# A change to a kernel

A Trainium2 kernel in Tile for eight cores. Each change is traced through the code before it is run; then its result is given, and at the end why.

## The inputs

From the reference program:

~~~python
kernel_name = 'mk_xattn_ffn_d1_seqx_r4_9c4b88'
~~~

The reference program's inputs, by name, type and shape, before any split over the cores:

~~~text
x: bfloat16 [2, 1024, 256]
ctx_1024: bfloat16 [2, 77, 256]
L0_xattn_q_w: bfloat16 [256, 256]
L0_xattn_q_b: bfloat16 [256]
L0_xattn_kv_w: bfloat16 [512, 256]
L0_xattn_kv_b: bfloat16 [512]
L0_xattn_qn_w: bfloat16 [16]
L0_xattn_qn_b: bfloat16 [16]
L0_xattn_kn_w: bfloat16 [16]
L0_xattn_kn_b: bfloat16 [16]
L0_xattn_out_w: bfloat16 [256, 256]
L0_xattn_out_b: bfloat16 [256]
L0_ffn_gate_w: bfloat16 [256, 8]
L0_ffn_w1: bfloat16 [8, 256, 1024]
L0_ffn_b1: bfloat16 [8, 1024]
L0_ffn_w2: bfloat16 [8, 1024, 256]
L0_ffn_b2: bfloat16 [8, 256]
~~~

## The kernel

This version passes the check below. Parts that the changes do not touch are left out, as marked.

~~~python
import numpy as np
import ml_dtypes
import concourse.bass as bass
import concourse.tile as tile
from concourse import mybir
from concourse.dve_ops import TENSOR_SCALAR_MUL_SAT as COPY
from concourse.libnrt import get_dma_mask_from_physical
from concourse.replica_groups import PhysicalAddress, logical_to_physical_core_id
BF = mybir.dt.bfloat16
F16 = mybir.dt.float16
F32 = mybir.dt.float32
U32 = mybir.dt.uint32
I32 = mybir.dt.int32
AF = mybir.ActivationFunctionType
ALU = mybir.AluOpType
AX = mybir.AxisListType
ENG = mybir.EngineType
H, HD, S2, D, F, E = 16, 16, 77, 256, 1024, 8
NF = F // 128
NS = 512
CAP = 256
WHY = "top-2 picks of 256 tokens: a count is in 1..256 after the clamp, an offset in 0..512"
def input_shard_spec():
    return {
        "x": ("core_a", ("core_b", "hbm"), None),
        "ctx_1024": ("core_a", None, None),
    }
def _consts():
    ident = np.eye(128, dtype=np.float32)
    g = np.arange(128) // HD
    cmat = ident - (g[:, None] == g[None, :]) / HD
    i = np.arange(128)
    utri = (i[:, None] < i[None, :]).astype(np.float32)
    mask = g[:, None] == np.arange(8)[None, :]
    early = np.concatenate([ident, cmat], 1).astype(ml_dtypes.bfloat16)
    late = np.concatenate([utri, mask], 1).astype(ml_dtypes.bfloat16)
    return early, late
def _rope():
    inv = 1.0 / 10000.0 ** (np.arange(0, HD, 2, dtype=np.float64) / HD)
    tab = np.zeros((8, 128, 2, 2, HD), np.float32)
    for r in range(8):
        pos = (r % 4) * 256 + 2 * np.arange(128)[:, None] + np.arange(2)[None]
        ang = (pos[..., None].astype(np.float32) * inv.astype(np.float32)).astype(np.float64)
        tab[r, :, 0, :, 0::2] = tab[r, :, 0, :, 1::2] = np.cos(ang) * 0.25
        tab[r, :, 1, :, 0::2] = -np.sin(ang) * 0.25
        tab[r, :, 1, :, 1::2] = np.sin(ang) * 0.25
    return tab.reshape(8 * 128, 4 * HD)
def kernel(tc, ins, outs):
# ... lines 49 to 56 left out
    with (
        tc.tile_pool(name="w", bufs=1) as W,
        tc.tile_pool(name="wk", bufs=2) as K,
        tc.tile_pool(name="ps", bufs=6, space=bass.MemoryType.PSUM) as P,
    ):
        x = W.tile([128, 2, D], BF, name="x")
        ctx = W.tile([S2, D], BF, name="ctx")
        kvw = W.tile([128, 4, D], BF, name="kvw")
        qw = W.tile([128, 2, D], BF, name="qw")
        ow = W.tile([128, 2, D], BF, name="ow")
        ce = W.tile([128, 256], BF, name="ce")
        cl = W.tile([128, 128 + 8], BF, name="cl")
        iota = W.tile([128, NS], F16, name="iota")
        rope = W.tile([128, 2, 2, HD], F32, name="rope")
        nrow = W.tile([1, 4, HD], BF, name="nrow")
        qb = W.tile([128, 2], BF, name="qb")
        kvb = W.tile([128, 2], BF, name="kvb")
        obc = W.tile([128, 2], BF, name="obc")
        vb = W.tile([1, D], BF, name="vb")
        ob = W.tile([1, D], BF, name="ob")
        gw = W.tile([128, 2, E], BF, name="gw")
        b1r = W.tile([128, 128], BF, name="b1r")
        b2 = W.tile([E, D], BF, name="b2")
        w1 = [W.tile([128, 2, F], BF, name=f"w1_{e}") for e in range(E)]
        w2 = [W.tile([128, NF, D], BF, name=f"w2_{e}") for e in range(E)]
# ... lines 82 to 109 left out
        ident, cmat = ce[:, 0:128], ce[:, 128:256]
        utri = cl[:, 0:128]
        kmask = W.tile([128, 8, S2], BF, name="kmask")
        R2 = range(2)
        def bank(shape, dt=F32, tag="p", bufs=None, name="pt"):
            return P.tile(shape, dt, tag=tag, name=name, **({"bufs": bufs} if bufs else {}))
        hv = lambda ap: ap.rearrange("p (h d) -> p h d", h=H)
        def rstd(dst, src, epscol, scale=1.0):
            nc.scalar.activation(out=dst, in_=src, func=AF.Ln, bias=epscol, scale=scale)
            nc.scalar.activation(out=dst, in_=dst, func=AF.Exp, scale=-0.5)
        def hilo(dst, src):
            nc.vector.tensor_copy(out=dst[..., 0, :], in_=src)
            nc.vector.tensor_tensor(out=dst[..., 1, :], in0=src, in1=dst[..., 0, :], op=ALU.subtract)
        ones = W.tile([128, 128], BF, name="ones")
        c256 = W.tile([128, 128], BF, name="c256")
        eps = W.tile([128, 2], F32, name="eps")
        kpad = W.tile([S2, H, 32], BF, name="kpad")
        vaug = W.tile([S2, H, 17], BF, name="vaug")
        qpad = [W.tile([128, H, 32], BF, name=f"qpad{t}") for t in R2]
        sel = W.tile([128, 2, E, CAP], BF, name="sel")
        yT = W.tile([128, 2, NS + CAP], BF, name="yT")
        landing = W.tile([128, 8, 2, D], BF, name="landing")
        iota8 = W.tile([128, E], U32, name="iota8")
        clamp = W.tile([1, 2, E], F32, name="clamp")
        xn = W.tile([128, 2, D], BF, name="xn")
        mv1 = W.tile([128, 2, 2], F32, name="mv1")
        rs1 = W.tile([128, 2], F32, name="rs1")
        qwT = W.tile([128, 2, D], BF, name="qwT")
        owT = W.tile([128, 2, D], BF, name="owT")
        kwT = W.tile([128, 2, D], BF, name="kwT")
        vwT = W.tile([128, 2, D], BF, name="vwT")
        ctxT = W.tile([128, 2, S2], BF, name="ctxT")
        xnT = [W.tile([128, 2, 128], BF, name=f"xnT{t}") for t in R2]
        xT = [W.tile([128, 2, 128], BF, name=f"xT{t}") for t in R2]
        nw = W.tile([128, 4, HD], BF, name="nw")
        qbr = W.tile([1, D], BF, name="qbr")
        kbr = W.tile([1, D], BF, name="kbr")
        def wT(src, dst, rhs, eng):
            ps = bank([128, 2, 2, 128])
            for ch in R2:
                for o in R2:
                    nc.tensor.matmul(ps[:, ch, o, :], lhsT=src[:, o, ch * 128 : ch * 128 + 128], rhs=rhs, start=True, stop=True)
            eng(out=dst[:], in_=ps[:].rearrange("p c o n -> p c (o n)"))
        def tr2(src, dst, eng):
            ps = bank([128, 2, 128], BF)
            for ch in R2:
                nc.tensor.transpose(ps[:, ch, :], src(ch), ident)
            eng(out=dst[:], in_=ps[:])
        junk = W.tile([128, 512], BF, name="junk")
        vcopy, acopy = nc.vector.tensor_copy, nc.scalar.copy
# ... lines 160 to 162 left out
        with tc.manual_schedule(engines={ENG.PE, ENG.DVE, ENG.Activation, ENG.Pool}):
# ... lines 164 to 173 left out
            nc.vector.memset(qpad[0][:], 0.0)
            nc.vector.memset(qpad[1][:], 0.0)
            acc = [bank([128, 512], tag="acc", bufs=2, name=f"acc{t}") for t in R2]
            accd = [acc[t][:, 0:D] for t in R2]
            def warm(n, to=acc[0], cols=512):
                for _ in range(n):
                    nc.tensor.matmul(to[:, 0:cols], lhsT=ones[:], rhs=junk[:, 0:cols], start=True, stop=True, skip_group_check=True)
            warm(7)
            for t in R2:
                st = K.tile([128, 6], F32, name="st")
                nc.vector.bn_stats(out=st[:], in_=x[:, t, :])
                nc.vector.bn_aggr(out=mv1[:, t, :], in_=st[:])
                rstd(rs1[:, t : t + 1], mv1[:, t, 1:2], eps[:, 0:1])
# ... lines 187 to 192 left out
            acopy(out=ctxT[:], in_=ps[:, :, 0:S2])
            def centred_row(b, dst):
                ps = bank([1, D])
                for o in R2:
                    nc.tensor.matmul(ps[:, o * 128 : o * 128 + 128], lhsT=b[:, o : o + 1], rhs=cmat, start=True, stop=True)
                acopy(out=dst[:], in_=ps[:])
# ... lines 199 to 202 left out
            for t in R2:
                q = bank([128, D])
                qps.append(q)
                for ch in R2:
                    nc.tensor.matmul(q[:], lhsT=xnT[t][:, ch, :], rhs=qwT[:, ch, :], start=ch == 0, stop=False)
                nc.tensor.matmul(q[:], lhsT=ones[0:1, :], rhs=qbr[:], start=False, stop=True)
            wT(kvw[:, 0:2], kwT, cmat, acopy)
            centred_row(kvb, kbr)
            kps = bank([S2, D])
            for ch in R2:
                nc.tensor.matmul(kps[:], lhsT=ctxT[:, ch, :], rhs=kwT[:, ch, :], start=ch == 0, stop=False)
            nc.tensor.matmul(kps[:], lhsT=ones[0:1, 0:S2], rhs=kbr[:], start=False, stop=True)
            nps = bank([128, 4, HD])
            nc.tensor.matmul(nps[:], lhsT=ones[0:1, :], rhs=nrow[:], start=True, stop=True)
            vcopy(out=nw[:], in_=nps[:])
            def square(src, n, name):
                sq = W.tile([n, D], F32, name=name)
                nc.scalar.activation(out=sq[:], in_=src, func=AF.Square)
                return sq
            def headsum(sq, n, name):
                ms = W.tile([n, H], F32, name=name)
                nc.vector.reduce_sum(out=ms[:], in_=sq[:].rearrange("p (h d) -> p h d", h=H), axis=AX.X)
                return ms
            def headrs(ms, n, name):
                rs = W.tile([n, H], F32, name=name)
                rstd(rs[:], ms[:], eps[0:n, 1:2], 1.0 / HD)
                return rs
            for t in R2:
                nc.tensor.matmul(accd[t], lhsT=ident, rhs=x[:, t, :], start=True, stop=False, skip_group_check=True)
            tabA = W.tile([128, 2, HD], BF, name="tabA")
            tabB = W.tile([128, 2, HD], BF, name="tabB")
            tabR = W.tile([128, 2, HD], BF, name="tabR")
            tmpR = W.tile([128, 2, HD], F32, name="tmpR")
            tmpS = W.tile([128, 2, HD], F32, name="tmpS")
            nsw = W.tile([128, 2, HD], BF, name="nsw")
# ... lines 238 to 247 left out
            kt = W.tile([S2, H, HD], BF, name="kt")
            kc = W.tile([S2, H, HD], BF, name="kc")
            hk = lambda ap: ap.unsqueeze(1).to_broadcast([S2, H, HD])
            hb = lambda ap: ap.unsqueeze(1).to_broadcast([128, H, HD])
            qc = [W.tile([128, H, HD], BF, name=f"qc{t}") for t in R2]
            qsb = [W.tile([128, H, HD], BF, name=f"qsb{t}") for t in R2]
            qsw = [W.tile([128, H, HD], BF, name=f"qsw{t}") for t in R2]
            t1 = [W.tile([128, H, HD], BF, name=f"t1{t}") for t in R2]
            t2 = [W.tile([128, H, HD], BF, name=f"t2{t}") for t in R2]
            qrs = [None, None]
            def q_in(t):
                q = qps[t]
                acopy(out=qsb[t][:], in_=hv(q[:]))
                q4 = q[:].rearrange("p (h i two) -> p h i two", h=H, two=2)
                s4 = qsw[t][:].rearrange("p h (i two) -> p h i two", two=2)
                for s in R2:
                    acopy(out=s4[:, :, :, s], in_=q4[:, :, :, 1 - s])
            def q_rope(t):
                nc.vector.tensor_tensor(out=t1[t][:], in0=qsb[t][:], in1=hb(tabA[:, t, :]), op=ALU.mult)
                nc.vector.tensor_tensor(out=t2[t][:], in0=qsw[t][:], in1=hb(tabB[:, t, :]), op=ALU.mult)
                nc.vector.tensor_add(out=t1[t][:], in0=t1[t][:], in1=t2[t][:])
            def q_out(t):
                nc.vector.tensor_tensor(out=t1[t][:], in0=t1[t][:], in1=qrs[t][:].unsqueeze(2).to_broadcast([128, H, HD]), op=ALU.mult)
                nc.vector.tensor_tensor(out=qc[t][:], in0=t1[t][:], in1=hb(tabR[:, t, :]), op=ALU.add)
                nc.gpsimd.tensor_copy(out=qpad[t][:, :, 0:HD], in_=qc[t][:])
            q0sq = square(qps[0][:], 128, "q0sq")
            q0m = headsum(q0sq, 128, "q0m")
            q1sq = square(qps[1][:], 128, "q1sq")
            q_in(0)
            ksq = square(kps[:], S2, "ksq")
            q1m = headsum(q1sq, 128, "q1m")
            km = headsum(ksq, S2, "km")
            qrs[0] = headrs(q0m, 128, "q0r")
            krs = headrs(km, S2, "kr")
            q_rope(0)
            nc.vector.tensor_tensor(out=kt[:], in0=hv(kps[:]), in1=krs[:].unsqueeze(2).to_broadcast([S2, H, HD]), op=ALU.mult)
            nc.vector.tensor_tensor(out=kt[:], in0=kt[:], in1=hk(nw[0:S2, 0, :]), op=ALU.mult)
            nc.vector.tensor_tensor(out=kc[:], in0=kt[:], in1=hk(nw[0:S2, 1, :]), op=ALU.add)
            nc.gpsimd.tensor_copy(out=kpad[:, :, 0:HD], in_=kc[:])
            q_in(1)
            kT = W.tile([128, 2, S2], BF, name="kT")
            kbd = [W.tile([128, 8, S2], BF, name=f"kbd{hh}") for hh in R2]
            kTp = W.tile([128, 4, S2], BF, name="kTp")
            ps = bank([128, 2, S2 + 1], BF)
            for hh in R2:
                nc.tensor.transpose(ps[:, hh, 0:S2], kc[:, 8 * hh : 8 * hh + 8, :], ident[0:S2, 0:S2])
            acopy(out=kT[:], in_=ps[:, :, 0:S2])
            tr2(lambda ch: x[:, 0, ch * 128 : ch * 128 + 128], xT[0], acopy)
            tr2(lambda ch: x[:, 1, ch * 128 : ch * 128 + 128], xT[1], acopy)
            qrs[1] = headrs(q1m, 128, "q1r")
            nc.gpsimd.tensor_tensor(out=kbd[1][:], in0=kmask[:], in1=kT[:, 1, :].unsqueeze(1).to_broadcast([128, 8, S2]), op=ALU.mult)
            q_out(0)
            nc.vector.tensor_tensor(out=kbd[0][:], in0=kmask[:], in1=kT[:, 0, :].unsqueeze(1).to_broadcast([128, 8, S2]), op=ALU.mult)
            qT = [W.tile([128, 2, 128], BF, name=f"qT{t}") for t in R2]
            tr2(lambda ch: qc[0][:, 8 * ch : 8 * ch + 8, :], qT[0], acopy)
            q_rope(1)
            q_out(1)
            ps = bank([128, 4, S2 + 1], BF)
            for hg in range(4):
                nc.tensor.transpose(ps[:, hg, 0:S2], kpad[:, 4 * hg : 4 * hg + 4, :], ident[0:S2, 0:S2])
            acopy(out=kTp[:], in_=ps[:, :, 0:S2])
            def maxima(t, hqs):
                for hq in hqs:
                    hh, h0 = hq // 2, (hq % 2) * 4
                    s1 = bank([128, 4, S2])
                    nc.tensor.matmul(s1[:], lhsT=qT[t][:, hh, :], rhs=kbd[hh][:, h0 : h0 + 4, :], start=True, stop=True)
                    nc.vector.reduce_max(out=qpad[t][:, 4 * hq : 4 * hq + 4, HD : HD + 1], in_=s1[:], axis=AX.X)
            qTp = [W.tile([128, 4, 128], BF, name=f"qTp{t}") for t in R2]
            pT = [W.tile([S2, 4, 4, 128], BF, name=f"pT{t}") for t in R2]
            def qpadT(t, eng):
                ps = bank([128, 4, 128], BF)
                for hg in range(4):
                    nc.tensor.transpose(ps[:, hg, :], qpad[t][:, 4 * hg : 4 * hg + 4, :], ident)
                eng(out=qTp[t][:], in_=ps[:])
            def scores(t, g):
                sT = bank([S2, 4, 128])
                for hg in range(4):
                    nc.tensor.matmul(sT[:, hg, :], lhsT=kTp[32 * g : 32 * g + 32, hg, :], rhs=qTp[t][32 * g : 32 * g + 32, hg, :], start=True, stop=True)
                nc.scalar.activation(out=pT[t][:, g], in_=sT[:], func=AF.Exp)
            oT = [W.tile([128, 2, 128], BF, name=f"oT{t}") for t in R2]
            on = [W.tile([128, H, HD], BF, name=f"on{t}") for t in R2]
            def values(t, o, g):
                for hg in range(4):
                    h = 4 * hg + g
                    nc.tensor.matmul(o[:, h, :], lhsT=pT[t][:, g, hg, :], rhs=vaug[:, h, :], start=True, stop=True)
            def normalise(t, o):
                ors = K.tile([128, H], F32, name="ors")
                nc.vector.reciprocal(out=ors[:], in_=o[:, :, 16])
                nc.vector.tensor_tensor(out=on[t][:], in0=o[:, :, 0:HD], in1=ors[:].unsqueeze(2).to_broadcast([128, H, HD]), op=ALU.mult)
            ghl = W.tile([128, 2, 2, E], BF, name="ghl")
            Ghl = W.tile([128, 2, 2, E], BF, name="Ghl")
            obg = W.tile([1, 2, E], BF, name="obg")
            gwc = W.tile([128, 2, E], F32, name="gwc")
            Gf = W.tile([128, 2, E], F32, name="Gf")
            obf = W.tile([1, E], F32, name="obf")
            maxima(0, range(4))
            tr2(lambda ch: qc[1][:, 8 * ch : 8 * ch + 8, :], qT[1], acopy)
            wT(kvw[:, 2:4], vwT, ident, acopy)
            maxima(1, range(2))
            qpadT(0, acopy)
            maxima(1, range(2, 4))
            scores(0, 0)
            scores(0, 1)
            vps = bank([S2, D])
            for ch in R2:
                nc.tensor.matmul(vps[:], lhsT=ctxT[:, ch, :], rhs=vwT[:, ch, :], start=ch == 0, stop=False)
            nc.tensor.matmul(vps[:], lhsT=ones[0:1, 0:S2], rhs=vb[:], start=False, stop=True)
            scores(0, 2)
            gmean = bank([128, E])
            for ch in R2:
                nc.tensor.matmul(gmean[:], lhsT=c256[:], rhs=gw[:, ch, :], start=ch == 0, stop=ch == 1)
            qpadT(1, vcopy)
            nc.vector.tensor_tensor(out=gwc[:], in0=gw[:], in1=gmean[:].unsqueeze(1).to_broadcast([128, 2, E]), op=ALU.subtract)
            vcopy(out=vaug[:, :, 0:HD], in_=hv(vps[:]))
            hilo(ghl, gwc[:])
            scores(0, 3)
            scores(1, 0)
            scores(1, 1)
            gps = bank([128, 3, E])
            for c in R2:
                for i in range(4):
                    nc.tensor.matmul(gps[:, c, :], lhsT=ow[:, i // 2, c * 128 : c * 128 + 128], rhs=ghl[:, i // 2, i % 2, :], start=i == 0, stop=i == 3)
            for i in range(4):
                nc.tensor.matmul(gps[0:1, 2, :], lhsT=obc[:, i // 2 : i // 2 + 1], rhs=ghl[:, i // 2, i % 2, :], start=i == 0, stop=i == 3)
            o0 = bank([128, H, 17])
            for g in range(4):
                values(0, o0, g)
            vcopy(out=Gf[:], in_=gps[:, 0:2, :])
            vcopy(out=obf[:], in_=gps[0:1, 2, :])
            normalise(0, o0)
            hilo(Ghl, Gf[:])
            hilo(obg, obf[:])
            scores(1, 2)
            wT(ow, owT, ident, vcopy)
            lg = bank([128, 2, E], name="lg")
            for t in R2:
                for i in range(4):
                    nc.tensor.matmul(lg[:, t, :], lhsT=xT[t][:, i // 2, :], rhs=ghl[:, i // 2, i % 2, :], start=t == 0 and i == 0, stop=False, skip_group_check=True)
            scores(1, 3)
            tr2(lambda ch: on[0][:, 8 * ch : 8 * ch + 8, :], oT[0], vcopy)
            for t in R2:
                for i in R2:
                    nc.tensor.matmul(lg[:, t, :], lhsT=ones[0:1, :], rhs=obg[:, i, :], start=False, stop=False, skip_group_check=True)
                nc.tensor.matmul(accd[t], lhsT=ones[0:1, :], rhs=ob[:], start=False, stop=False, skip_group_check=True)
            def project(t):
                for i in range(4):
                    nc.tensor.matmul(lg[:, t, :], lhsT=oT[t][:, i // 2, :], rhs=Ghl[:, i // 2, i % 2, :], start=False, stop=i == 3, skip_group_check=True)
                for ch in R2:
                    nc.tensor.matmul(accd[t], lhsT=oT[t][:, ch, :], rhs=owT[:, ch, :], start=False, stop=ch == 1, skip_group_check=True)
            project(0)
            cm = W.tile([128, 2, 2, 2, E], BF, name="cm")
            mm = W.tile([128, 2, E], BF, name="mm")
            top = W.tile([128, 2, 8], F32, name="top")
            tix = W.tile([128, 2, 8], U32, name="tix")
            dl = W.tile([128, 2], F32, name="dl")
            mv2 = W.tile([128, 2, 2], F32, name="mv2")
            rs2 = W.tile([128, 2], F32, name="rs2")
            xn2 = W.tile([128, 2, D], BF, name="xn2")
            g12 = W.tile([128, 2, 2], F32, name="g12")
            ge = W.tile([128, 2], F32, name="ge")
            slot = W.tile([128, 2, E], F32, name="slot")
            ints = W.tile([1, 2, E], I32, name="ints")
            i8 = iota8[:].unsqueeze(1).to_broadcast([128, 2, E])
            cnt = bank([1, 2, E])
            pos = bank([128, 3, E])
            def pick(e):
                for t in R2:
                    w = CAP if t else 128
                    nc.vector.tensor_scalar(out=sel[:, t, e, 0:w], in0=iota[:, 0:w], scalar1=slot[:, t, e : e + 1], scalar2=None, op0=ALU.is_equal)
            def choose(t):
                nc.vector.max(out=top[:, t, :], in_=lg[:, t, :])
                nc.vector.max_index(out=tix[:, t, :], in_max=top[:, t, :], in_values=lg[:, t, :])
                nc.vector.tensor_tensor(out=dl[:, t : t + 1], in0=top[:, t, 1:2], in1=top[:, t, 0:1], op=ALU.subtract)
                tb = tix[:, t, 0:2].unsqueeze(2).to_broadcast([128, 2, E])
                nc.vector.tensor_tensor(out=cm[:, t, :, 0, :], in0=i8, in1=tb, op=ALU.is_equal)
                nc.vector.tensor_tensor(out=cm[:, t, :, 1, :], in0=i8, in1=tb, op=ALU.is_gt)
                nc.vector.tensor_add(out=mm[:, t], in0=cm[:, t, 0, 0, :], in1=cm[:, t, 1, 0, :])
            def count(t):
                for i in R2:
                    nc.tensor.matmul(pos[:, t, :], lhsT=utri, rhs=cm[:, t, i, 0, :], start=t + i == 0, stop=False, skip_group_check=True)
                if t:
                    for i in R2:
                        nc.tensor.matmul(pos[:, 1, :], lhsT=ones[:], rhs=cm[:, 0, i, 0, :], start=False, stop=i == 1, skip_group_check=True)
                for i in R2:
                    nc.tensor.matmul(cnt[:], lhsT=ones[:, 0:1], rhs=cm[:, t, i], start=t + i == 0, stop=t + i == 2)
            def stats(t):
                st = K.tile([128, 6], F32, name="st")
                nc.vector.bn_stats(out=st[:], in_=accd[t])
                nc.vector.scalar_tensor_tensor(out=slot[:, t, :], in0=pos[:, t, :], scalar=1.0, in1=mm[:, t, :], op0=ALU.add, op1=ALU.mult)
                nc.vector.bn_aggr(out=mv2[:, t, :], in_=st[:])
                rstd(rs2[:, t : t + 1], mv2[:, t, 1:2], eps[:, 0:1])
                nc.scalar.activation(out=ge[:, t : t + 1], in_=dl[:, t : t + 1], func=AF.Exp, scale=rs2[:, t : t + 1])
            def apply(t):
                nc.vector.tensor_scalar(out=xn2[:, t, :], in0=accd[t], scalar1=mv2[:, t, 0:1], scalar2=rs2[:, t : t + 1], op0=ALU.subtract, op1=ALU.mult)
            o1 = bank([128, H, 17])
            for g in range(4):
                values(1, o1, g)
            choose(0)
            normalise(1, o1)
            tr2(lambda ch: on[1][:, 8 * ch : 8 * ch + 8, :], oT[1], acopy)
            count(0)
            stats(0)
            project(1)
            choose(1)
            count(1)
            apply(0)
            stats(1)
            nc.vector.tensor_tensor(out=ints[:], in0=cnt[:], in1=clamp[:], op=ALU.max)
            pick(0)
            apply(1)
            pick(1)
            nc.vector.tensor_scalar(out=g12[:, :, 1], in0=ge[:], scalar1=1.0, scalar2=None, op0=ALU.add)
            nc.vector.reciprocal(out=g12[:, :, 0], in_=g12[:, :, 1])
            nc.vector.tensor_tensor(out=g12[:, :, 1], in0=ge[:], in1=g12[:, :, 0], op=ALU.mult)
            dummy = W.tile([128, 1], F32, name="dummy")
            nc.scalar.activation(out=dummy[:], in_=ge[:, 1:2], func=AF.Gelu)
            def load(eng, ap, hi):
                _, vals = nc.values_load_multi_w_load_instructions(ap, engines=[eng], min_val=0, max_val=hi, skip_runtime_bounds_check_because=WHY)
                return vals
            iv = ints[:].rearrange("p a e -> p (a e)")
            pe_n = load(ENG.PE, iv[:, 0:E], CAP)
            act_n = load(ENG.Activation, iv[:, 0:E], CAP)
            dve_v = load(ENG.DVE, iv, NS)
            hT = [W.tile([128, NF, CAP], BF, name=f"hT{i}") for i in R2]
            xg = [W.tile([128, 2, CAP], BF, name=f"xg{i}") for i in range(3)]
            s_ev = tc.alloc_semaphore("s_ev")
            sg = W.tile([128, 2, NS], BF, name="sg")
            sgT = W.tile([128, 4, 2, 128], BF, name="sgT")
            cst = {eng: [getattr(nc, eng).to_reg(v) for v in vs] for eng, vs in (("tensor", (1,)), ("scalar", (1, CAP, 2)), ("vector", (1, CAP, 2, NS + CAP)))}
            def shapes(e):
                r1, r2 = nc.tensor.shape_register(2 * e), nc.tensor.shape_register(2 * e + 1)
                c1, = cst["tensor"]
                one = (c1, c1)
                nc.tensor.move_shape([r1, r2], [[(c1, pe_n[e]), one, one, one], [(0, pe_n[e]), one, one, one]])
                ra = nc.scalar.shape_register(e)
                c1, cap, c2 = cst["scalar"]
                one = (c1, c1)
                nc.scalar.move_shape([ra], [[(c1, act_n[e]), (cap, c2), one, one]])
                rv, ry = nc.vector.shape_register(2 * e), nc.vector.shape_register(2 * e + 1)
                c1, cap, c2, wide = cst["vector"]
                one = (c1, c1)
                nc.vector.move_shape([rv, ry], [[(c1, dve_v[e]), (cap, c2), one, one], [(c1, dve_v[e]), (wide, c2), one, one]])
                return r1, r2, ra, rv, ry
            def gather(e):
                r1, _, ra, rv, _ = rg[e]
                ps = bank([128, 2, CAP], name="ga")
                for ch in R2:
                    for t in R2:
                        nc.tensor.matmul(ps[:, ch, :].shape_from_register(r1), lhsT=xn2[:, t, ch * 128 : ch * 128 + 128], rhs=sel[:, t, e, :].shape_from_register(r1), start=t == 0, stop=t == 1)
                if e < 2:
                    vcopy(out=xg[e % 3][:].shape_from_register(rv), in_=ps[:].shape_from_register(rv))
                else:
                    nc.scalar.activation(out=xg[e % 3][:].shape_from_register(ra), in_=ps[:].shape_from_register(ra), func=AF.Copy)
            def up(e):
                r1, r2, ra, _, _ = rg[e]
                for b in range(4):
                    ps = bank([128, 2, CAP], name="up")
                    for j in R2:
                        f = 2 * b + j
                        for ch in R2:
                            nc.tensor.matmul(ps[:, j, :].shape_from_register(r1), lhsT=w1[e][:, ch, f * 128 : f * 128 + 128], rhs=xg[e % 3][:, ch, :].shape_from_register(r1), start=j + ch == 0, stop=False, skip_group_check=True)
                        nc.tensor.matmul(ps[:, j, :].shape_from_register(r1), lhsT=b1r[:], rhs=ident[:, e * NF + f : e * NF + f + 1].to_broadcast([128, CAP]).shape_from_register(r2), start=False, stop=True, skip_group_check=True)
                    nc.scalar.activation(out=hT[e % 2][:, 2 * b : 2 * b + 2, :].shape_from_register(ra), in_=ps[:].shape_from_register(ra), func=AF.Gelu)
            def down(e):
                r1, _, _, rv, ry = rg[e]
                ps = bank([128, 2, CAP], name="dn")
                for h in R2:
                    for f in range(NF):
                        nc.tensor.matmul(ps[:, h, :].shape_from_register(r1), lhsT=w2[e][:, f, h * 128 : h * 128 + 128], rhs=hT[e % 2][:, f, :].shape_from_register(r1), start=f == 0, stop=f == NF - 1)
                with tc.tile_critical(name=f"ev{e}", done={(s_ev, 1): [yT, ps]}):
                    nc.vector.custom_op(COPY, out=yT[:, :, bass.ds(dve_v[E + e], CAP)].shape_from_register(ry), in0=ps[:].shape_from_register(rv), s0=1.0, s1=1.0, imm2=3.38e38).then_inc(s_ev, 1)
            gateb = W.tile([128, 2, E], BF, name="gateb")
            gm = W.tile([128, 2, 2, E], F32, name="gm")
            psum = W.tile([128, 3, E], F32, name="psum")
            pall = W.tile([128, 2, E], F32, name="pall")
            pm = W.tile([128, 2, 2, E], F32, name="pm")
            place = W.tile([128, 2, 2], F32, name="place")
            gateT = W.tile([E, 2, 128], BF, name="gateT")
            def scatter_places():
                nc.gpsimd.tensor_tensor(out=gm[:], in0=cm[:, :, :, 0, :], in1=g12[:].unsqueeze(3).to_broadcast([128, 2, 2, E]), op=ALU.mult)
                nc.gpsimd.tensor_tensor(out=gateb[:], in0=gm[:, :, 0], in1=gm[:, :, 1], op=ALU.add)
                nc.gpsimd.tensor_tensor(out=pall[:], in0=psum[:, 0:2, :], in1=psum[:, 2, :].unsqueeze(1).to_broadcast([128, 2, E]), op=ALU.add)
                nc.gpsimd.tensor_tensor(out=pm[:], in0=cm[:, :, :, 0, :], in1=pall[:].unsqueeze(2).to_broadcast([128, 2, 2, E]), op=ALU.mult)
            oh = [[W.tile([128, NS], BF, name=f"oh{t}{i}") for i in R2] for t in R2]
            def scatter_rows(t):
                for i in R2:
                    nc.vector.tensor_scalar(out=oh[t][i][:], in0=iota[:], scalar1=place[:, t, i : i + 1], scalar2=g12[:, t, i : i + 1], op0=ALU.is_equal, op1=ALU.mult)
                nc.vector.tensor_add(out=sg[:, t, :], in0=oh[t][0][:], in1=oh[t][1][:])
            def scatter_matrix(t):
                ps = bank([128, 4, 128], BF)
                for k in range(4):
                    nc.tensor.transpose(ps[:, k, :], sg[:, t, k * 128 : k * 128 + 128], ident)
                vcopy(out=sgT[:, :, t, :], in_=ps[:])
            def gate_transposed():
                nc.vector.reduce_sum(out=place[:], in_=pm[:], axis=AX.X)
                ps = bank([E, 2, 128], BF)
                for t in R2:
                    nc.tensor.transpose(ps[:, t, :], gateb[:, t, :], ident)
                vcopy(out=gateT[:], in_=ps[:])
            def gate_bias():
                for t in R2:
                    nc.tensor.matmul(accd[t], lhsT=gateT[:, t, :], rhs=b2[:], start=False, stop=False, skip_group_check=True)
            def all_places():
                for u in range(4):
                    nc.tensor.matmul(pos[:, 2, :], lhsT=ones[:], rhs=cm[:, u // 2, u % 2, 1, :], start=False, stop=u == 3, skip_group_check=True)
                nc.vector.tensor_scalar(out=psum[:], in0=pos[:], scalar1=0.5, scalar2=None, op0=ALU.add)
            rg = {}
# ... lines 555 to 558 left out
            pick(2)
            extra = {
                0: [all_places], 1: [scatter_places], 2: [gate_transposed], 3: [lambda: scatter_rows(0)], 4: [gate_bias, lambda: scatter_rows(1)],
                5: [lambda: scatter_matrix(0)], 6: [lambda: scatter_matrix(1)],
            }
            for e in range(E + 1):
# ... lines 565 to 575 left out
        ys = W.tile([128, 4, D], BF, name="ys")
# ... lines 577 to 584 left out
        res = W.tile([128, 2, D], BF, name="res")
# ... lines 586 to 617 left out
~~~

## The check

Each version is built for the chip and then run in the instruction-level simulator with its race detector on. The run must end, and the outputs must be finite and agree with the reference within bounds. A version can fail by a data race, a semaphore race, a deadlock, NaN or inf, wrong values, a read of memory that it has not written, or a refusal by the build. The simulator fills memory that was never written with NaN and refuses most reads of bytes that still belong to an earlier tile. Tile gives a tile its slot at its first write; tiles of one tag take their slots in the order in which the code first writes them, while other ready work may be reordered; a deadlock over slots is found when the kernel is built. The race detector takes semaphore waits and drains, with what follows from them, as order. Queue order serves between TensorE's matmuls and transposes, except in the row-tile case below; on another engine it does not order a compute instruction's write after an earlier compute instruction's read, whatever the distance. It also counts as data races, when nothing orders them, two engines on one PSUM bank and 32-partition quadrant, reads included; two matmuls from different row tiles of one tiling mode into one bank and quadrant; and two Pool instructions in which different Q7 cores both read or both write the same 16 partitions, the cores being counted from each operand's start partition. A wait on an engine's compute instruction covers its earlier compute instructions. Most reads of SBUF or PSUM bytes last written under another tensor's name are refused, padding included.

## Change 1, to the kernel above

~~~diff
--- before.py
+++ after.py
@@ -175,10 +175,10 @@
             nc.vector.memset(qpad[1][:], 0.0)
             acc = [bank([128, 512], tag="acc", bufs=2, name=f"acc{t}") for t in R2]
             accd = [acc[t][:, 0:D] for t in R2]
-            def warm(n, to=acc[0], cols=512):
+            def warm(n, cols=256, start=False):
                 for _ in range(n):
-                    nc.tensor.matmul(to[:, 0:cols], lhsT=ones[:], rhs=junk[:, 0:cols], start=True, stop=True, skip_group_check=True)
-            warm(7)
+                    nc.tensor.matmul(acc[0][:, 512 - cols :], lhsT=ones[:], rhs=junk[:, 0:cols], start=start, stop=False, skip_group_check=True)
+            warm(7, 512, True)
             for t in R2:
                 st = K.tile([128, 6], F32, name="st")
                 nc.vector.bn_stats(out=st[:], in_=x[:, t, :])
@@ -206,27 +206,46 @@
                 for ch in R2:
                     nc.tensor.matmul(q[:], lhsT=xnT[t][:, ch, :], rhs=qwT[:, ch, :], start=ch == 0, stop=False)
                 nc.tensor.matmul(q[:], lhsT=ones[0:1, :], rhs=qbr[:], start=False, stop=True)
-            wT(kvw[:, 0:2], kwT, cmat, acopy)
+            sq = [W.tile([128, D], F32, name=f"q{t}sq") for t in R2]
+            ksq = W.tile([S2, D], F32, name="ksq")
+            qm = W.tile([128, 2, H], F32, name="qm")
+            qr = W.tile([128, 2, H], F32, name="qr")
+            km = W.tile([S2, H], F32, name="km")
+            kr = W.tile([S2, H], F32, name="kr")
+            qsb = [W.tile([128, H, HD], BF, name=f"qsb{t}") for t in R2]
+            qsw = [W.tile([128, H, HD], BF, name=f"qsw{t}") for t in R2]
+            def square(dst, src):
+                nc.scalar.activation(out=dst[:], in_=src, func=AF.Square)
+            def headsum(dst, src):
+                nc.vector.reduce_sum(out=dst, in_=src[:].rearrange("p (h d) -> p h d", h=H), axis=AX.X)
+            def swapped(t, s):
+                q4 = qps[t][:].rearrange("p (h i two) -> p h i two", h=H, two=2)
+                s4 = qsw[t][:].rearrange("p h (i two) -> p h i two", two=2)
+                acopy(out=s4[:, :, :, s], in_=q4[:, :, :, 1 - s])
+            square(sq[0], qps[0][:])
+            square(sq[1], qps[1][:])
+            headsum(qm[:, 0, :], sq[0])
+            wT(kvw[:, 0:2], kwT, cmat, vcopy)
             centred_row(kvb, kbr)
+            nps = bank([128, 4, HD])
+            nc.tensor.matmul(nps[:], lhsT=ones[0:1, :], rhs=nrow[:], start=True, stop=True)
+            vcopy(out=nw[:], in_=nps[:])
+            headsum(qm[:, 1, :], sq[1])
+            acopy(out=qsb[0][:], in_=hv(qps[0][:]))
+            swapped(0, 0)
+            swapped(0, 1)
             kps = bank([S2, D])
             for ch in R2:
                 nc.tensor.matmul(kps[:], lhsT=ctxT[:, ch, :], rhs=kwT[:, ch, :], start=ch == 0, stop=False)
             nc.tensor.matmul(kps[:], lhsT=ones[0:1, 0:S2], rhs=kbr[:], start=False, stop=True)
-            nps = bank([128, 4, HD])
-            nc.tensor.matmul(nps[:], lhsT=ones[0:1, :], rhs=nrow[:], start=True, stop=True)
-            vcopy(out=nw[:], in_=nps[:])
-            def square(src, n, name):
-                sq = W.tile([n, D], F32, name=name)
-                nc.scalar.activation(out=sq[:], in_=src, func=AF.Square)
-                return sq
-            def headsum(sq, n, name):
-                ms = W.tile([n, H], F32, name=name)
-                nc.vector.reduce_sum(out=ms[:], in_=sq[:].rearrange("p (h d) -> p h d", h=H), axis=AX.X)
-                return ms
-            def headrs(ms, n, name):
-                rs = W.tile([n, H], F32, name=name)
-                rstd(rs[:], ms[:], eps[0:n, 1:2], 1.0 / HD)
-                return rs
+            square(ksq, kps[:])
+            acopy(out=qsb[1][:], in_=hv(qps[1][:]))
+            nc.scalar.activation(out=qr[:], in_=qm[:], func=AF.Ln, bias=eps[:, 1:2], scale=1.0 / HD)
+            swapped(1, 0)
+            nc.scalar.activation(out=kr[:], in_=km[:], func=AF.Ln, bias=eps[0:S2, 1:2], scale=1.0 / HD)
+            nc.scalar.activation(out=qr[:], in_=qr[:], func=AF.Exp, scale=-0.5)
+            nc.scalar.activation(out=kr[:], in_=kr[:], func=AF.Exp, scale=-0.5)
+            swapped(1, 1)
             for t in R2:
                 nc.tensor.matmul(accd[t], lhsT=ident, rhs=x[:, t, :], start=True, stop=False, skip_group_check=True)
             tabA = W.tile([128, 2, HD], BF, name="tabA")
@@ -250,41 +269,26 @@
             hk = lambda ap: ap.unsqueeze(1).to_broadcast([S2, H, HD])
             hb = lambda ap: ap.unsqueeze(1).to_broadcast([128, H, HD])
             qc = [W.tile([128, H, HD], BF, name=f"qc{t}") for t in R2]
-            qsb = [W.tile([128, H, HD], BF, name=f"qsb{t}") for t in R2]
-            qsw = [W.tile([128, H, HD], BF, name=f"qsw{t}") for t in R2]
             t1 = [W.tile([128, H, HD], BF, name=f"t1{t}") for t in R2]
             t2 = [W.tile([128, H, HD], BF, name=f"t2{t}") for t in R2]
-            qrs = [None, None]
-            def q_in(t):
-                q = qps[t]
-                acopy(out=qsb[t][:], in_=hv(q[:]))
-                q4 = q[:].rearrange("p (h i two) -> p h i two", h=H, two=2)
-                s4 = qsw[t][:].rearrange("p h (i two) -> p h i two", two=2)
-                for s in R2:
-                    acopy(out=s4[:, :, :, s], in_=q4[:, :, :, 1 - s])
-            def q_rope(t):
-                nc.vector.tensor_tensor(out=t1[t][:], in0=qsb[t][:], in1=hb(tabA[:, t, :]), op=ALU.mult)
-                nc.vector.tensor_tensor(out=t2[t][:], in0=qsw[t][:], in1=hb(tabB[:, t, :]), op=ALU.mult)
+            def q_mults(t, eng):
+                eng.tensor_tensor(out=t1[t][:], in0=qsb[t][:], in1=hb(tabA[:, t, :]), op=ALU.mult)
+                if t == 0:
+                    headsum(km[:], ksq)
+                eng.tensor_tensor(out=t2[t][:], in0=qsw[t][:], in1=hb(tabB[:, t, :]), op=ALU.mult)
+            def q_scaled(t):
                 nc.vector.tensor_add(out=t1[t][:], in0=t1[t][:], in1=t2[t][:])
+                nc.vector.tensor_tensor(out=t1[t][:], in0=t1[t][:], in1=qr[:, t, :].unsqueeze(2).to_broadcast([128, H, HD]), op=ALU.mult)
             def q_out(t):
-                nc.vector.tensor_tensor(out=t1[t][:], in0=t1[t][:], in1=qrs[t][:].unsqueeze(2).to_broadcast([128, H, HD]), op=ALU.mult)
                 nc.vector.tensor_tensor(out=qc[t][:], in0=t1[t][:], in1=hb(tabR[:, t, :]), op=ALU.add)
-                nc.gpsimd.tensor_copy(out=qpad[t][:, :, 0:HD], in_=qc[t][:])
-            q0sq = square(qps[0][:], 128, "q0sq")
-            q0m = headsum(q0sq, 128, "q0m")
-            q1sq = square(qps[1][:], 128, "q1sq")
-            q_in(0)
-            ksq = square(kps[:], S2, "ksq")
-            q1m = headsum(q1sq, 128, "q1m")
-            km = headsum(ksq, S2, "km")
-            qrs[0] = headrs(q0m, 128, "q0r")
-            krs = headrs(km, S2, "kr")
-            q_rope(0)
-            nc.vector.tensor_tensor(out=kt[:], in0=hv(kps[:]), in1=krs[:].unsqueeze(2).to_broadcast([S2, H, HD]), op=ALU.mult)
+            q_mults(0, nc.vector)
+            q_mults(1, nc.gpsimd)
+            q_scaled(0)
+            nc.vector.tensor_tensor(out=kt[:], in0=hv(kps[:]), in1=kr[:].unsqueeze(2).to_broadcast([S2, H, HD]), op=ALU.mult)
             nc.vector.tensor_tensor(out=kt[:], in0=kt[:], in1=hk(nw[0:S2, 0, :]), op=ALU.mult)
             nc.vector.tensor_tensor(out=kc[:], in0=kt[:], in1=hk(nw[0:S2, 1, :]), op=ALU.add)
+            q_out(0)
             nc.gpsimd.tensor_copy(out=kpad[:, :, 0:HD], in_=kc[:])
-            q_in(1)
             kT = W.tile([128, 2, S2], BF, name="kT")
             kbd = [W.tile([128, 8, S2], BF, name=f"kbd{hh}") for hh in R2]
             kTp = W.tile([128, 4, S2], BF, name="kTp")
@@ -292,16 +296,14 @@
             for hh in R2:
                 nc.tensor.transpose(ps[:, hh, 0:S2], kc[:, 8 * hh : 8 * hh + 8, :], ident[0:S2, 0:S2])
             acopy(out=kT[:], in_=ps[:, :, 0:S2])
-            tr2(lambda ch: x[:, 0, ch * 128 : ch * 128 + 128], xT[0], acopy)
-            tr2(lambda ch: x[:, 1, ch * 128 : ch * 128 + 128], xT[1], acopy)
-            qrs[1] = headrs(q1m, 128, "q1r")
             nc.gpsimd.tensor_tensor(out=kbd[1][:], in0=kmask[:], in1=kT[:, 1, :].unsqueeze(1).to_broadcast([128, 8, S2]), op=ALU.mult)
-            q_out(0)
             nc.vector.tensor_tensor(out=kbd[0][:], in0=kmask[:], in1=kT[:, 0, :].unsqueeze(1).to_broadcast([128, 8, S2]), op=ALU.mult)
             qT = [W.tile([128, 2, 128], BF, name=f"qT{t}") for t in R2]
             tr2(lambda ch: qc[0][:, 8 * ch : 8 * ch + 8, :], qT[0], acopy)
-            q_rope(1)
+            q_scaled(1)
             q_out(1)
+            for t in R2:
+                nc.gpsimd.tensor_copy(out=qpad[t][:, :, 0:HD], in_=qc[t][:])
             ps = bank([128, 4, S2 + 1], BF)
             for hg in range(4):
                 nc.tensor.transpose(ps[:, hg, 0:S2], kpad[:, 4 * hg : 4 * hg + 4, :], ident[0:S2, 0:S2])
@@ -342,26 +344,28 @@
             obf = W.tile([1, E], F32, name="obf")
             maxima(0, range(4))
             tr2(lambda ch: qc[1][:, 8 * ch : 8 * ch + 8, :], qT[1], acopy)
-            wT(kvw[:, 2:4], vwT, ident, acopy)
+            tr2(lambda ch: x[:, 0, ch * 128 : ch * 128 + 128], xT[0], acopy)
             maxima(1, range(2))
             qpadT(0, acopy)
             maxima(1, range(2, 4))
             scores(0, 0)
+            wT(kvw[:, 2:4], vwT, ident, vcopy)
             scores(0, 1)
+            qpadT(1, vcopy)
+            scores(0, 2)
             vps = bank([S2, D])
             for ch in R2:
                 nc.tensor.matmul(vps[:], lhsT=ctxT[:, ch, :], rhs=vwT[:, ch, :], start=ch == 0, stop=False)
             nc.tensor.matmul(vps[:], lhsT=ones[0:1, 0:S2], rhs=vb[:], start=False, stop=True)
-            scores(0, 2)
+            vcopy(out=vaug[:, :, 0:HD], in_=hv(vps[:]))
+            scores(0, 3)
             gmean = bank([128, E])
             for ch in R2:
                 nc.tensor.matmul(gmean[:], lhsT=c256[:], rhs=gw[:, ch, :], start=ch == 0, stop=ch == 1)
-            qpadT(1, vcopy)
             nc.vector.tensor_tensor(out=gwc[:], in0=gw[:], in1=gmean[:].unsqueeze(1).to_broadcast([128, 2, E]), op=ALU.subtract)
-            vcopy(out=vaug[:, :, 0:HD], in_=hv(vps[:]))
             hilo(ghl, gwc[:])
-            scores(0, 3)
             scores(1, 0)
+            wT(ow, owT, ident, vcopy)
             scores(1, 1)
             gps = bank([128, 3, E])
             for c in R2:
@@ -369,31 +373,31 @@
                     nc.tensor.matmul(gps[:, c, :], lhsT=ow[:, i // 2, c * 128 : c * 128 + 128], rhs=ghl[:, i // 2, i % 2, :], start=i == 0, stop=i == 3)
             for i in range(4):
                 nc.tensor.matmul(gps[0:1, 2, :], lhsT=obc[:, i // 2 : i // 2 + 1], rhs=ghl[:, i // 2, i % 2, :], start=i == 0, stop=i == 3)
+            vcopy(out=Gf[:], in_=gps[:, 0:2, :])
+            vcopy(out=obf[:], in_=gps[0:1, 2, :])
+            hilo(Ghl, Gf[:])
+            hilo(obg, obf[:])
             o0 = bank([128, H, 17])
             for g in range(4):
                 values(0, o0, g)
-            vcopy(out=Gf[:], in_=gps[:, 0:2, :])
-            vcopy(out=obf[:], in_=gps[0:1, 2, :])
             normalise(0, o0)
-            hilo(Ghl, Gf[:])
-            hilo(obg, obf[:])
             scores(1, 2)
-            wT(ow, owT, ident, vcopy)
+            tr2(lambda ch: x[:, 1, ch * 128 : ch * 128 + 128], xT[1], vcopy)
+            scores(1, 3)
             lg = bank([128, 2, E], name="lg")
             for t in R2:
                 for i in range(4):
                     nc.tensor.matmul(lg[:, t, :], lhsT=xT[t][:, i // 2, :], rhs=ghl[:, i // 2, i % 2, :], start=t == 0 and i == 0, stop=False, skip_group_check=True)
-            scores(1, 3)
             tr2(lambda ch: on[0][:, 8 * ch : 8 * ch + 8, :], oT[0], vcopy)
             for t in R2:
                 for i in R2:
                     nc.tensor.matmul(lg[:, t, :], lhsT=ones[0:1, :], rhs=obg[:, i, :], start=False, stop=False, skip_group_check=True)
                 nc.tensor.matmul(accd[t], lhsT=ones[0:1, :], rhs=ob[:], start=False, stop=False, skip_group_check=True)
             def project(t):
+                for ch in R2:
+                    nc.tensor.matmul(accd[t], lhsT=oT[t][:, ch, :], rhs=owT[:, ch, :], start=False, stop=ch == 1, skip_group_check=True)
                 for i in range(4):
                     nc.tensor.matmul(lg[:, t, :], lhsT=oT[t][:, i // 2, :], rhs=Ghl[:, i // 2, i % 2, :], start=False, stop=i == 3, skip_group_check=True)
-                for ch in R2:
-                    nc.tensor.matmul(accd[t], lhsT=oT[t][:, ch, :], rhs=owT[:, ch, :], start=False, stop=ch == 1, skip_group_check=True)
             project(0)
             cm = W.tile([128, 2, 2, 2, E], BF, name="cm")
             mm = W.tile([128, 2, E], BF, name="mm")
@@ -405,6 +409,8 @@
             xn2 = W.tile([128, 2, D], BF, name="xn2")
             g12 = W.tile([128, 2, 2], F32, name="g12")
             ge = W.tile([128, 2], F32, name="ge")
+            nm = W.tile([128, 2], F32, name="nm")
+            cst = {eng: [getattr(nc, eng).to_reg(v) for v in vs] for eng, vs in (("tensor", (1,)), ("scalar", (1, CAP, 2)), ("vector", (1, CAP, 2, NS + CAP)))}
             slot = W.tile([128, 2, E], F32, name="slot")
             ints = W.tile([1, 2, E], I32, name="ints")
             i8 = iota8[:].unsqueeze(1).to_broadcast([128, 2, E])
@@ -414,10 +420,10 @@
                 for t in R2:
                     w = CAP if t else 128
                     nc.vector.tensor_scalar(out=sel[:, t, e, 0:w], in0=iota[:, 0:w], scalar1=slot[:, t, e : e + 1], scalar2=None, op0=ALU.is_equal)
-            def choose(t):
+            def choose(t, mid=lambda: None):
                 nc.vector.max(out=top[:, t, :], in_=lg[:, t, :])
+                mid()
                 nc.vector.max_index(out=tix[:, t, :], in_max=top[:, t, :], in_values=lg[:, t, :])
-                nc.vector.tensor_tensor(out=dl[:, t : t + 1], in0=top[:, t, 1:2], in1=top[:, t, 0:1], op=ALU.subtract)
                 tb = tix[:, t, 0:2].unsqueeze(2).to_broadcast([128, 2, E])
                 nc.vector.tensor_tensor(out=cm[:, t, :, 0, :], in0=i8, in1=tb, op=ALU.is_equal)
                 nc.vector.tensor_tensor(out=cm[:, t, :, 1, :], in0=i8, in1=tb, op=ALU.is_gt)
@@ -430,50 +436,47 @@
                         nc.tensor.matmul(pos[:, 1, :], lhsT=ones[:], rhs=cm[:, 0, i, 0, :], start=False, stop=i == 1, skip_group_check=True)
                 for i in R2:
                     nc.tensor.matmul(cnt[:], lhsT=ones[:, 0:1], rhs=cm[:, t, i], start=t + i == 0, stop=t + i == 2)
+            def slots(t):
+                nc.vector.scalar_tensor_tensor(out=slot[:, t, :], in0=pos[:, t, :], scalar=1.0, in1=mm[:, t, :], op0=ALU.add, op1=ALU.mult)
+            st2 = [W.tile([128, 6], F32, name=f"st2{t}") for t in R2]
             def stats(t):
-                st = K.tile([128, 6], F32, name="st")
-                nc.vector.bn_stats(out=st[:], in_=accd[t])
-                nc.vector.scalar_tensor_tensor(out=slot[:, t, :], in0=pos[:, t, :], scalar=1.0, in1=mm[:, t, :], op0=ALU.add, op1=ALU.mult)
-                nc.vector.bn_aggr(out=mv2[:, t, :], in_=st[:])
+                nc.vector.bn_aggr(out=mv2[:, t, :], in_=st2[t][:])
                 rstd(rs2[:, t : t + 1], mv2[:, t, 1:2], eps[:, 0:1])
-                nc.scalar.activation(out=ge[:, t : t + 1], in_=dl[:, t : t + 1], func=AF.Exp, scale=rs2[:, t : t + 1])
             def apply(t):
-                nc.vector.tensor_scalar(out=xn2[:, t, :], in0=accd[t], scalar1=mv2[:, t, 0:1], scalar2=rs2[:, t : t + 1], op0=ALU.subtract, op1=ALU.mult)
+                nc.vector.scalar_tensor_tensor(out=nm[:, t : t + 1], in0=mv2[:, t, 0:1], scalar=-1.0, in1=rs2[:, t : t + 1], op0=ALU.mult, op1=ALU.mult)
+                nc.scalar.activation(out=xn2[:, t, :], in_=accd[t], func=AF.Identity, scale=rs2[:, t : t + 1], bias=nm[:, t : t + 1])
             o1 = bank([128, H, 17])
             for g in range(4):
                 values(1, o1, g)
-            choose(0)
+            nc.vector.bn_stats(out=st2[0][:], in_=accd[0])
+            choose(0, lambda: stats(0))
+            apply(0)
             normalise(1, o1)
-            tr2(lambda ch: on[1][:, 8 * ch : 8 * ch + 8, :], oT[1], acopy)
+            tr2(lambda ch: on[1][:, 8 * ch : 8 * ch + 8, :], oT[1], vcopy)
             count(0)
-            stats(0)
+            slots(0)
             project(1)
-            choose(1)
+            nc.vector.bn_stats(out=st2[1][:], in_=accd[1])
+            choose(1, lambda: stats(1))
             count(1)
-            apply(0)
-            stats(1)
+            apply(1)
+            nc.scalar.preload_act_table_set("gelu_and_others")
             nc.vector.tensor_tensor(out=ints[:], in0=cnt[:], in1=clamp[:], op=ALU.max)
+            slots(1)
             pick(0)
-            apply(1)
-            pick(1)
-            nc.vector.tensor_scalar(out=g12[:, :, 1], in0=ge[:], scalar1=1.0, scalar2=None, op0=ALU.add)
-            nc.vector.reciprocal(out=g12[:, :, 0], in_=g12[:, :, 1])
-            nc.vector.tensor_tensor(out=g12[:, :, 1], in0=ge[:], in1=g12[:, :, 0], op=ALU.mult)
-            dummy = W.tile([128, 1], F32, name="dummy")
-            nc.scalar.activation(out=dummy[:], in_=ge[:, 1:2], func=AF.Gelu)
             def load(eng, ap, hi):
                 _, vals = nc.values_load_multi_w_load_instructions(ap, engines=[eng], min_val=0, max_val=hi, skip_runtime_bounds_check_because=WHY)
                 return vals
             iv = ints[:].rearrange("p a e -> p (a e)")
             pe_n = load(ENG.PE, iv[:, 0:E], CAP)
+            dve_n = load(ENG.DVE, iv[:, 0:E], CAP)
             act_n = load(ENG.Activation, iv[:, 0:E], CAP)
-            dve_v = load(ENG.DVE, iv, NS)
+            pick(1)
             hT = [W.tile([128, NF, CAP], BF, name=f"hT{i}") for i in R2]
             xg = [W.tile([128, 2, CAP], BF, name=f"xg{i}") for i in range(3)]
             s_ev = tc.alloc_semaphore("s_ev")
             sg = W.tile([128, 2, NS], BF, name="sg")
             sgT = W.tile([128, 4, 2, 128], BF, name="sgT")
-            cst = {eng: [getattr(nc, eng).to_reg(v) for v in vs] for eng, vs in (("tensor", (1,)), ("scalar", (1, CAP, 2)), ("vector", (1, CAP, 2, NS + CAP)))}
             def shapes(e):
                 r1, r2 = nc.tensor.shape_register(2 * e), nc.tensor.shape_register(2 * e + 1)
                 c1, = cst["tensor"]
@@ -486,7 +489,7 @@
                 rv, ry = nc.vector.shape_register(2 * e), nc.vector.shape_register(2 * e + 1)
                 c1, cap, c2, wide = cst["vector"]
                 one = (c1, c1)
-                nc.vector.move_shape([rv, ry], [[(c1, dve_v[e]), (cap, c2), one, one], [(c1, dve_v[e]), (wide, c2), one, one]])
+                nc.vector.move_shape([rv, ry], [[(c1, dve_n[e]), (cap, c2), one, one], [(c1, dve_n[e]), (wide, c2), one, one]])
                 return r1, r2, ra, rv, ry
             def gather(e):
                 r1, _, ra, rv, _ = rg[e]
@@ -515,7 +518,7 @@
                     for f in range(NF):
                         nc.tensor.matmul(ps[:, h, :].shape_from_register(r1), lhsT=w2[e][:, f, h * 128 : h * 128 + 128], rhs=hT[e % 2][:, f, :].shape_from_register(r1), start=f == 0, stop=f == NF - 1)
                 with tc.tile_critical(name=f"ev{e}", done={(s_ev, 1): [yT, ps]}):
-                    nc.vector.custom_op(COPY, out=yT[:, :, bass.ds(dve_v[E + e], CAP)].shape_from_register(ry), in0=ps[:].shape_from_register(rv), s0=1.0, s1=1.0, imm2=3.38e38).then_inc(s_ev, 1)
+                    nc.vector.custom_op(COPY, out=yT[:, :, bass.ds(dve_o[e], CAP)].shape_from_register(ry), in0=ps[:].shape_from_register(rv), s0=1.0, s1=1.0, imm2=3.38e38).then_inc(s_ev, 1)
             gateb = W.tile([128, 2, E], BF, name="gateb")
             gm = W.tile([128, 2, 2, E], F32, name="gm")
             psum = W.tile([128, 3, E], F32, name="psum")
@@ -547,6 +550,12 @@
             def gate_bias():
                 for t in R2:
                     nc.tensor.matmul(accd[t], lhsT=gateT[:, t, :], rhs=b2[:], start=False, stop=False, skip_group_check=True)
+            def gate_values():
+                nc.vector.tensor_tensor(out=dl[:], in0=top[:, :, 1], in1=top[:, :, 0], op=ALU.subtract)
+                nc.vector.tensor_tensor(out=ge[:], in0=dl[:], in1=rs2[:], op=ALU.mult)
+                nc.scalar.activation(out=ge[:], in_=ge[:], func=AF.Tanh, scale=0.5)
+                for i in R2:
+                    nc.gpsimd.tensor_scalar(out=g12[:, :, i], in0=ge[:], scalar1=0.5 if i else -0.5, scalar2=0.5, op0=ALU.mult, op1=ALU.add)
             def all_places():
                 for u in range(4):
                     nc.tensor.matmul(pos[:, 2, :], lhsT=ones[:], rhs=cm[:, u // 2, u % 2, 1, :], start=False, stop=u == 3, skip_group_check=True)
@@ -556,9 +565,10 @@
             gather(0)
             rg[1] = shapes(1)
             gather(1)
+            dve_o = load(ENG.DVE, iv[:, E:], NS)
             pick(2)
             extra = {
-                0: [all_places], 1: [scatter_places], 2: [gate_transposed], 3: [lambda: scatter_rows(0)], 4: [gate_bias, lambda: scatter_rows(1)],
+                0: [all_places, gate_values], 1: [scatter_places], 2: [gate_transposed], 3: [lambda: scatter_rows(0)], 4: [gate_bias, lambda: scatter_rows(1)],
                 5: [lambda: scatter_matrix(0)], 6: [lambda: scatter_matrix(1)],
             }
             for e in range(E + 1):
~~~

### Trace

1. The diff in order.
 - `warm`: new signature; the target is `acc[0][:, 512 - cols :]` (tag "acc", 2 banks), with `start` a parameter.
 - q/k block: new W tiles `sq`, `ksq`, `qm`, `qr`, `km`, `kr`; `qsb`, `qsw` move up. Squares, head sums, Ln and Exp are reordered over ACT and DVE; the tag "p" order becomes kwT, kbr, nps, kps.
 - `q_mults`, `q_scaled`, `q_out` replace the rope helpers; `headsum(km[:], ksq)` sits inside `q_mults`; `q_mults(1)` goes to Pool.
 - Both `xT` transposes, the `vwT` and `owT` products, `vps` and `qpadT(1)` move; some evacuations change engine.
 - `project`: accd before lg.
 - `choose`, `stats`, `apply`, `slots`: `st2` and `nm` are new; `apply` goes to ACT; `cst` moves up; a table preload replaces the dummy Gelu.
 - Register loads: `dve_v` splits into `dve_n` and `dve_o`.
 - `gate_values`: Tanh form, run as an extra at e = 0.

2. `warm`. `warm(7, 512, True)` writes `acc[0][:, 0:512]` from `junk[:, 0:512]`: 512 fp32, one bank. Does the open group harm accd? `accd[0]` later begins with `start=True`, which per the Trainium skill's PSUM page clears the bits of the whole 2 KiB bank and overwrites. A later default call with start False would write columns 256..511, disjoint from `accd[0]` at 0..255, and would leave its bits alone. No printed line makes such a call. Closed by `start=start` and the slice `512 - cols :`.

3. Tag "p" slots, six. Written in order: q0, q1, kwT (A), kbr (B), nps (C), kps (D). That is six if nothing is freed. A is freed by `vcopy` on DVE, whose predecessor `headsum(qm[:, 0, :], sq[0])` needs only `square(sq[0], ...)`. B is freed by an ACT copy after both squares. C is freed by `vcopy(out=nw[:], ...)`. The next tile, for kT, waits for kc, by which time A, B and C can be free. No slot cycle shows here.

4. q statistics. ACT issues `square(sq[0])` and `square(sq[1])`; DVE issues `headsum(qm[:, 0, :], sq[0])` and later `headsum(qm[:, 1, :], sq[1])`. The Ln reading `qm[:]` comes after both in the code. All 32 columns of qm are written under the name qm before the read, and `eps[:, 1:2]` as a `[128, 1]` bias is legal on ACT. Closed by the second `headsum`.

5. k statistics. Who writes km before its first read? The new lines, in code order:
 - `km = W.tile([S2, H], F32, name="km")`
 - `square(ksq, kps[:])`
 - `nc.scalar.activation(out=kr[:], in_=km[:], func=AF.Ln, bias=eps[0:S2, 1:2], scale=1.0 / HD)`
 - `nc.scalar.activation(out=kr[:], in_=kr[:], func=AF.Exp, scale=-0.5)`
 - then the table tiles and `def q_mults(t, eng)`, containing `if t == 0: headsum(km[:], ksq)`
 - `q_mults(0, nc.vector)`.

 The definition of `q_mults` emits nothing. Its call comes after the tables, well after the Ln. Python emits the Ln on km first, the reduce into km second.

6. Could another line fill km earlier? `km` is new as a tile at this spot; in the passing code the name was bound by `km = headsum(ksq, S2, "km")`, below the left-out table lines, so those unchanged lines, which stand above that binding, could not have used km. The square writes ksq, not km. Pool `W` has bufs=1 and the tile has its own name, so it shares its slot with no other named tile. The first write of km is therefore the reduce in `q_mults(0)`.

7. Could scheduling move the reduce ahead of the Ln? Dependencies are taken from the access history in traced order. With Ln first, the pair is a read followed by a write: the reduce must wait for the Ln, not the reverse. ACT is also in the manual schedule, and nothing between the two lines reverses them. Every legal order has Ln reading 77 x 16 fp32 words that nothing wrote. As a tile gets its slot at its first write, the read even precedes the placement. If it reached the simulator as data, it would be NaN fill, going through Ln and Exp into kr, then `kt`, `kc`, `kpad` and every score. The earliest offence is the read itself.

8. `q_mults(1, nc.gpsimd)`: operands `qsb[1]`, `qsw[1]`, `tabA`, `tabB` and outputs t1, t2 are all in SBUF and partition-aligned at 0, so Pool touches no PSUM. ACT wrote `qsb[1]` and both halves of `qsw[1]` (`swapped(1, 0)`, `swapped(1, 1)`) before. t1 and t2 are separate tiles, and each Q7 core works on its own 16 partitions. `q_scaled(1)` on DVE follows by tracked dependencies. Closes.

9. Moved transposes. `xT[0]` and `xT[1]` are both written before the `lg` loop reads them. `vwT` precedes `vps`, `vaug` is filled before `values(0, ...)`, and `wT(ow, owT, ...)` precedes `project(0)`. `Ghl` and `obg` also precede their matmuls. Each evacuation follows its PE writes. Closes by code order.

10. Router tail. `bn_stats` on `accd[0]` follows `project(0)`; `choose(0, lambda: stats(0))` puts `rs2` before `apply(0)`. There `nm = -mean * rstd` and Identity gives `x * rstd + nm`, equal to the old form. `slots(t)` follows `count(t)` and `mm`, and `pick` follows `slots`. `count(0)` and `count(1)` still open `pos` with `start` only at t + i = 0. No missing writer.

11. Gate values. With z = dl * rs2, tanh(z/2) gives 0.5 - 0.5 tanh = 1 / (1 + exp z) for i = 0 and the complement for i = 1, matching the old g12. `extra[0]` runs it before `scatter_places` at `extra[1]`. The loop body is left out, but the dictionary order is plain. Operands are in SBUF, legal for Pool.

12. Offsets. `dve_n` covers `iv[:, 0:E]`, used by `shapes`; `dve_o` covers `iv[:, E:]`, indexed by e and bound before the expert loop. `dve_o[e]` equals the old `dve_v[E + e]`. `cst` is bound before `shapes`. Closes.

13. Weighing. The k statistics decide. The Ln on km is traced before its only writer on every schedule, so it is no matter of timing, and since the write is traced second it is ordered after the read: not a race. NaN would be the consequence if the read were let through, so that is the nearest alternative; wrong finite values are unlikely because the bytes are unwritten. The forecast is that the kernel fails by reading km before it has been written.

Verdict before the run: it reads memory that it has not written, or goes out of bounds (chance of passing: 3 in 100).

### Result

The version read memory that it had not written, or went out of bounds.

~~~text
concourse.bass_interp.WorkerFailure: Worker process crashed during simulation: 1 (exit code 1), 2 (exit code 1), 3 (exit code 1), 4 (exit code 1), 5 (exit code 1), 6 (exit code 1), 7 (exit code 1), 8 (exit code 1)
Worker 1 raised RuntimeError: Attempt to read data for sbuf tensor km_282 (id: 76) accessed memory that's uninitialized
(The other workers' errors are in this exception's `raised`, and on stderr.)
~~~

## Trying a fix

Steps 5 to 7 found this fault: `km_282`, uninitialized on worker 1, is the tile `km` whose only writer sits in `q_mults`, traced after the Ln. The repair must put the reduce between `square(ksq, kps[:])` and that Ln; this keeps the new ACT order.

~~~diff
--- before.py
+++ after.py
@@ -240,4 +240,5 @@
             nc.tensor.matmul(kps[:], lhsT=ones[0:1, 0:S2], rhs=kbr[:], start=False, stop=True)
             square(ksq, kps[:])
+            headsum(km[:], ksq)
             acopy(out=qsb[1][:], in_=hv(qps[1][:]))
             nc.scalar.activation(out=qr[:], in_=qm[:], func=AF.Ln, bias=eps[:, 1:2], scale=1.0 / HD)
@@ -274,6 +275,4 @@
             def q_mults(t, eng):
                 eng.tensor_tensor(out=t1[t][:], in0=qsb[t][:], in1=hb(tabA[:, t, :]), op=ALU.mult)
-                if t == 0:
-                    headsum(km[:], ksq)
                 eng.tensor_tensor(out=t2[t][:], in0=qsw[t][:], in1=hb(tabB[:, t, :]), op=ALU.mult)
             def q_scaled(t):
~~~

The reduce now writes all 77 by 16 words of `km` before the Ln reads them. DVE waits for `square(ksq, kps[:])`, which depends on the earlier copies into `kwT` and `kbr`, so no circular wait arises, and no PSUM tile is added. The other new tiles have writers ahead of their readers. The remaining risk is a second fault in the reordered tail or beside left-out lines, hidden until now by the early stop. Chance of passing: 85 in 100.

The patched version passed the check.

The run confirms that moving `headsum(km[:], ksq)` cures the fault; the patched version was not run on a chip. It gives up the reduce's place between the two multiplies of `q_mults(0, nc.vector)`, so DVE meets the wait for `ksq` before either multiply. The new order of ACT, with the Ln and the Exps between the copies, stays. The code shows one other place to mend: the Ln and the Exp on `kr` could move below the call `q_mults(0, nc.vector)`, since `kr` is first read by the multiply into `kt`.

## Why change 1 failed

The deciding rule is the check's own: most reads of never-written memory are refused, the Ln's read of `km` here among them. Tile takes dependencies from the traced order, so a writer traced after a reader is made to wait for it and cannot feed it. Before the change `km = headsum(ksq, S2, "km")` came before `krs = headrs(km, S2, "kr")`.

A chip would be harmed too (not run): by the code, `kr` would come from whatever those bytes held, and it scales `kt`, hence `kc` and the scores.

The trace in hindsight. The forecast was right, and by the real cause. Step 5 decided it, and steps 6 and 7 hold: no other writer, no reordering. The result settles the doubt in step 7 about NaN: the read itself was refused. Step 6 argued past left-out lines from where `km` was bound before; step 11 left the expert loop's body unseen, so its order rests on the dictionary alone. The pass of the patched version shows no second fault behind this one.

To carry over. When a reordering moves a producer into a helper function, place it at the helper's call, not its definition, and check that this call precedes every read that needs what it writes.
